# A change to a kernel

A Trainium2 kernel in Tile for eight cores. Each change is traced through the code before it is run; then its result is given, and at the end why.

## The inputs

From the reference program:

~~~python
kernel_name = 'mk_perceiver_d1_seqx_r4_1ae3d5'
~~~

The reference program's inputs, by name, type and shape, before any split over the cores:

~~~text
x: bfloat16 [2, 64, 256]
ctx_1024: bfloat16 [2, 1024, 256]
L0_xattn_Wq: bfloat16 [256, 1024]
L0_xattn_Wkv: bfloat16 [256, 2048]
L0_xattn_null_key: bfloat16 [64]
L0_xattn_null_value: bfloat16 [64]
L0_xattn_Wout: bfloat16 [1024, 256]
L0_xattn_bout: bfloat16 [256]
L0_attn_Wq: bfloat16 [256, 256]
L0_attn_Wk: bfloat16 [256, 256]
L0_attn_Wv: bfloat16 [256, 512]
L0_attn_Wg: bfloat16 [256, 512]
L0_attn_Wgk1: bfloat16 [256, 16]
L0_attn_Wgk2: bfloat16 [16, 256]
L0_attn_bgk2: bfloat16 [256]
L0_attn_Wo: bfloat16 [512, 256]
L0_attn_g_norm_weight: bfloat16 [128]
L0_ffn_wg: bfloat16 [256, 8]
L0_ffn_fc1_w: bfloat16 [8, 1024, 256]
L0_ffn_fc1_b: bfloat16 [8, 1024]
L0_ffn_fc2_w: bfloat16 [8, 1024, 256]
L0_ffn_fc2_b: bfloat16 [8, 256]
L0_ffn_ln_gamma: bfloat16 [256]
L0_ffn_ln_beta: bfloat16 [256]
~~~

## The kernel

This version passes the check below.

~~~python
import math
import ml_dtypes
import numpy as np
from concourse import bass, mybir
BF = mybir.dt.bfloat16
F32 = mybir.dt.float32
ACT = mybir.ActivationFunctionType
ALU = mybir.AluOpType
AX = mybir.AxisListType
STAGE = 0
HEAD4 = ("core_a", "core_b")
ALL8 = ("core_a", "core_b", "hbm")
def input_shard_spec():
    return {
        "ctx_1024": ("hbm", None, None),
        "L0_xattn_Wq": (None, HEAD4),
        "L0_attn_Wq": (None, HEAD4),
        "L0_attn_Wk": (None, HEAD4),
        "L0_attn_Wv": (None, HEAD4),
        "L0_attn_Wg": (None, HEAD4),
        "L0_attn_Wgk2": (None, HEAD4),
        "L0_attn_bgk2": (HEAD4,),
        "L0_ffn_fc1_w": (ALL8, None, None),
        "L0_ffn_fc1_b": (ALL8, None),
        "L0_ffn_fc2_w": (ALL8, None, None),
        "L0_ffn_fc2_b": (ALL8, None),
    }
def _constants():
    eye = np.eye(128)
    cols = {}
    parts = []
    pos = 0
    def add(name, a):
        nonlocal pos
        full = np.zeros((128, a.shape[1]))
        full[: a.shape[0]] = a
        cols[name] = (pos, pos + a.shape[1])
        parts.append(full)
        pos += a.shape[1]
    add("ident", eye)
    half = np.arange(128) // 64
    add("block", (half[:, None] == half[None, :]).astype(float))
    add("eye2", np.concatenate([np.eye(64), np.eye(64)], 0))
    t = np.arange(128)
    add("tri", (t[:, None] < t[None, :]).astype(float))
    t = np.arange(64)
    spans, masks = [], []
    for hs in (32, 16, 8, 4, 2, 1):
        mid = t // (2 * hs) * (2 * hs) + hs
        u, tt, mm = t[:, None], t[None, :], mid[None, :]
        left = (tt < mm) & (u > tt) & (u < mm)
        right = (tt >= mm) & (u >= mm) & (u <= tt)
        spans.append((left | right).astype(float))
        same = (t[:, None] // (2 * hs)) == (t[None, :] // (2 * hs))
        masks.append((same & (t[:, None] < mid[:, None]) & (t[None, :] >= mid[None, :])) * 0.125)
    add("spans", np.concatenate(spans, 1))
    diag = np.eye(64) * 0.0625
    add("masks", np.concatenate([np.concatenate(masks[:3] + [diag], 1), np.concatenate(masks[3:] + [diag], 1)], 0))
    add("iota8", np.tile(np.arange(8.0), (128, 1)))
    return np.concatenate(parts, 1).astype(ml_dtypes.bfloat16), cols
def kernel(tc, ins, outs):
    engines = {mybir.EngineType.PE, mybir.EngineType.Activation, mybir.EngineType.DVE}
    with tc.manual_schedule(engines=engines):
        _kernel(tc, {k: v[:] for k, v in ins.items()}, outs[0][:])
def _kernel(tc, ins, out):
    nc = tc.nc
    groups = [list(range(8))]
    PE, V, S, P, SP = nc.tensor, nc.vector, nc.scalar, nc.gpsimd, nc.sync
    const_np, ccols = _constants()
    const_d = nc.inline_tensor(const_np, name="consts")
    NCONST = const_np.shape[1]
    with tc.sbuf_pool(name="sb", bufs=1) as sb:
        def T(name, shape, dt=BF):
            return sb.tile(shape, dt, name=name)
        ctx = T("ctx", [128, 8, 256])
        x = T("x", [128, 256])
        idt = T("idt", [128, 128])
        cs1 = T("cs1", [128, 192])
        cst = T("cst", [128, NCONST - 320])
        wq = T("wq", [128, 2, 256])
        wk = T("wk", [128, 2, 256])
        wv = T("wv", [128, 2, 256])
        wout = T("wout", [128, 8, 256])
        nv = T("nv", [128, 128])
        nk = T("nk", [128, 1])
        aq = T("aq", [128, 2, 64])
        ak = T("ak", [128, 2, 64])
        av = T("av", [128, 2, 128])
        ag = T("ag", [128, 2, 128])
        gk1 = T("gk1", [128, 2, 16])
        gk2 = T("gk2", [16, 64])
        wo = T("wo", [128, 4, 256])
        gnw = T("gnw", [128, 1])
        f1 = T("f1", [128, 8, 256])
        f2 = T("f2", [128, 8, 256])
        wg = T("wg", [128, 2, 8])
        bout = T("bout", [1, 256])
        bgk = T("bgk", [1, 64])
        b1 = T("b1", [1, 1024])
        b2 = T("b2", [1, 256])
        gamma = T("gamma", [128, 256])
        beta = T("beta", [128, 256])
        pid_sp = nc.sync.partition_id()
        pid_v = nc.vector.partition_id()
        ctx_v = ins["ctx_1024"].rearrange("b (p c) d -> (b p) c d", p=128)
        chunk2 = lambda w: w.rearrange("(c p) n -> p c n", p=128)
        row = lambda a: a.rearrange("(o d) -> o d", o=1)
        col = lambda a: a.rearrange("(d o) -> d o", o=1)
        wkv = chunk2(ins["L0_xattn_Wkv"])
        off = (pid_sp // 2) * 256
        SP.dma_start(out=x[:], in_=ins["x"].rearrange("b t d -> (b t) d"))
        SP.dma_start(out=idt[:], in_=const_d[:, 0:128])
        SP.dma_start(out=ctx[:, 0:4], in_=ctx_v[:, 0:4])
        SP.dma_start(out=ctx[:, 4:8], in_=ctx_v[:, 4:8])
        SP.dma_start(out=wk[:], in_=wkv[:, :, bass.ds(off, 256)])
        SP.dma_start(out=wq[:], in_=chunk2(ins["L0_xattn_Wq"]))
        SP.dma_start(out=wv[:], in_=wkv[:, :, bass.ds(off + 1024, 256)])
        SP.dma_start(out=cs1[:], in_=const_d[:, 128:320])
        P.dma_start(out=nk[0:64], in_=col(ins["L0_xattn_null_key"]))
        P.dma_start(out=nk[64:128], in_=col(ins["L0_xattn_null_key"]))
        for j in range(2):
            P.dma_start(out=nv[:, 64 * j : 64 * j + 64], in_=row(ins["L0_xattn_null_value"]).to_broadcast((128, 64)))
        P.dma_start(out=gk1[:], in_=chunk2(ins["L0_attn_Wgk1"]))
        P.dma_start(out=gk2[:], in_=ins["L0_attn_Wgk2"])
        P.dma_start(out=bout[:], in_=row(ins["L0_xattn_bout"]))
        P.dma_start(out=bgk[:], in_=row(ins["L0_attn_bgk2"]))
        SP.dma_start(out=f1[:], in_=ins["L0_ffn_fc1_w"].rearrange("e (p c) d -> (e p) c d", p=128))
        SP.dma_start(out=wout[:], in_=chunk2(ins["L0_xattn_Wout"]))
        SP.dma_start(out=cst[:], in_=const_d[:, 320:])
        SP.dma_start(out=wg[:], in_=chunk2(ins["L0_ffn_wg"]))
        SP.dma_start(out=ak[:], in_=chunk2(ins["L0_attn_Wk"]))
        SP.dma_start(out=aq[:], in_=chunk2(ins["L0_attn_Wq"]))
        SP.dma_start(out=ag[:], in_=chunk2(ins["L0_attn_Wg"]))
        SP.dma_start(out=av[:], in_=chunk2(ins["L0_attn_Wv"]))
        SP.dma_start(out=gnw[:], in_=col(ins["L0_attn_g_norm_weight"]))
        SP.dma_start(out=wo[:], in_=chunk2(ins["L0_attn_Wo"]))
        SP.dma_start(out=b1[:], in_=ins["L0_ffn_fc1_b"])
        SP.dma_start(out=b2[:], in_=ins["L0_ffn_fc2_b"])
        SP.dma_start(out=f2[:], in_=ins["L0_ffn_fc2_w"].rearrange("e (p c) d -> (e p) c d", p=128))
        SP.dma_start(out=gamma[:], in_=row(ins["L0_ffn_ln_gamma"]).to_broadcast((128, 256)))
        SP.dma_start(out=beta[:], in_=row(ins["L0_ffn_ln_beta"]).to_broadcast((128, 256)))
        C = lambda n: cst[:, ccols[n][0] - 320 : ccols[n][1] - 320]
        ident = idt[:]
        tri = C("tri")
        block, eye2 = cs1[:, 0:128], cs1[:, 128:192]
        spans = C("spans")[0:64]
        masks = C("masks").rearrange("p (i t) -> p i t", i=4)
        iota8 = C("iota8")
        S.preload_act_table_set("abs_reciprocal_sqrt_and_small")
        warm = T("warm", [128, 512])
        V.memset(warm[:], 0.0)
        ones_t, nones_t, mean_t = T("ones_t", [128, 128]), T("nones_t", [128, 128]), T("mean_t", [128, 128])
        eps5 = T("eps5", [128, 1], F32)
        V.memset(eps5[:], 1e-5)
        V.memset(ones_t[:], 1.0)
        V.memset(nones_t[:], -1.0)
        V.memset(mean_t[:], 1.0 / 128)
        ones, nones, mean, ones1 = ones_t[:], nones_t[:], mean_t[:], ones_t[0:1]
        qbd = T("qbd", [128, 2, 128])
        V.memset(qbd[:], 0.0)
        def stats(src, name):
            st = T(name + "_st", [128, 6], F32)
            mv = T(name + "_mv", [128, 2], F32)
            V.bn_stats(out=st[:], in_=src)
            V.bn_aggr(out=mv[:], in_=st[:])
            return mv
        def act_rstd(mv, name):
            rs = T(name + "_rs", [128, 1], F32)
            S.activation(rs[:], mv[:, 1:2], ACT.Abs_reciprocal_sqrt, bias=eps5[:])
            return rs
        mine1 = [T(f"mine1{p}", [128, 64]) for p in range(2)]
        every1 = [T(f"every1{p}", [128, 8, 64]) for p in range(2)]
        mine2 = T("mine2", [128, 64])
        every2 = T("every2", [128, 8, 64])
        mine3 = [T(f"mine3{j}", [128, 128]) for j in range(2)]
        every3 = [T(f"every3{j}", [128, 8, 128]) for j in range(2)]
        with tc.psum_pool(name="p1", bufs=1) as p1:
            w1 = lambda name, shape, dt=F32: p1.tile(shape, dt, name=name, tag="w", bufs=3)
            s1 = lambda name, shape, dt=F32: p1.tile(shape, dt, name=name, tag="s", bufs=4)
            wu_cur = [p1.tile([128, 512], F32, name="wu")]
            def fill(n, cols=512):
                for i in range(n):
                    PE.matmul(wu_cur[0][:, 0:cols], warm[:, 0:128], warm[:, 0:cols], start=True, stop=True)
            fill(4)
            fill(1, 256)
            mv0 = stats(x[:], "ln0")
            rs0 = act_rstd(mv0, "ln0")
            S.preload_act_table_set("exp_and_others")
            nkt = T("nkt", [128, 1])
            S.activation(nkt[:], nk[:], ACT.Tanh)
            blockf = T("blockf", [128, 128], F32)
            P.tensor_copy(blockf[:], block)
            ctxT = T("ctxT", [128, 2, 8, 128])
            kT = T("kT", [128, 2, 1024])
            def ctx_tr(h):
                for d in range(2):
                    t_ps = s1("ctxT_ps", [128, 4, 128], BF)
                    for c in range(4):
                        PE.transpose(t_ps[:, c, :], ctx[:, 4 * h + c, 128 * d : 128 * d + 128], ident)
                    V.tensor_copy(ctxT[:, d, 4 * h : 4 * h + 4], t_ps[:])
            def k_proj(p, h):
                k_ps = w1("k_ps", [128, 512])
                for d in range(2):
                    PE.matmul(k_ps[:], wk[:, d, 128 * p : 128 * p + 128], ctxT[:, d, 4 * h : 4 * h + 4, :], start=d == 0, stop=d == 1)
                S.activation(kT[:, p, 512 * h : 512 * h + 512], k_ps[:], ACT.Tanh)
            selb = T("selb", [128, 64])
            V.tensor_copy(selb[:], idt[:, bass.ds((pid_v % 2) * 64, 64)])
            selr0 = T("selr0", [128, 64])
            selm0 = T("selm0", [128, 64])
            V.tensor_scalar(out=selr0[:], in0=selb[:], scalar1=rs0[:], scalar2=None, op0=ALU.mult)
            V.tensor_scalar(out=selm0[:], in0=selb[:], scalar1=mv0[:, 0:1], scalar2=rs0[:], op0=ALU.mult, op1=ALU.mult)
            ctx_tr(0)
            q_ps = w1("q_ps", [128, 512])
            for d in range(2):
                PE.matmul(q_ps[:, 64 * d : 64 * d + 64], x[:, 128 * d : 128 * d + 128], selr0[:], start=True, stop=False)
                PE.matmul(q_ps[:, 64 * d : 64 * d + 64], nones, selm0[:], start=False, stop=True)
            xnT0 = T("xnT0", [128, 2, 64])
            V.tensor_copy(xnT0[:].rearrange("p a t -> p (a t)"), q_ps[:, 0:128])
            ctx_tr(1)
            for p in range(2):
                for d in range(2):
                    PE.matmul(q_ps[:, 128 + 64 * p : 192 + 64 * p], wq[:, d, 128 * p : 128 * p + 128], xnT0[:, d, :], start=d == 0, stop=d == 1)
            for j in range(2):
                sl = slice(64 * j, 64 * j + 64)
                S.activation(qbd[sl, :, sl], q_ps[sl, 128:256].rearrange("p (a q) -> p a q", a=2), ACT.Tanh)
            k_proj(0, 0)
            k_proj(0, 1)
            k_proj(1, 0)
            mx = T("mx", [128, 2, 2], F32)
            nm = T("nm", [128, 2], F32)
            nb = T("nb", [128, 2], F32)
            ncol = T("ncol", [128, 2], F32)
            pexp = T("pexp", [128, 2, 8, 128])
            PT = T("PT", [128, 2, 8, 128])
            v_sb = T("v_sb", [128, 8, 128])
            cT = T("cT", [128, 2, 128])
            acc = T("acc", [128, 2, 2], F32)
            pn = T("pn", [128, 2], F32)
            rd = T("rd", [128, 2], F32)
            dg = T("dg", [128, 2, 64], F32)
            dgn = T("dgn", [128, 2, 128])
            rdr = T("rdr", [128, 2, 64], F32)
            s_ps = {}
            def score(p, h):
                t_ = s_ps[p, h] = s1("s_ps", [128, 512])
                PE.matmul(t_[:], qbd[:, p, :], kT[:, p, 512 * h : 512 * h + 512], start=True, stop=True)
                V.tensor_reduce(out=mx[:, p, h : h + 1], in_=t_[:], axis=AX.X, op=ALU.max)
            def row_max(p):
                V.tensor_scalar(out=nm[:, p : p + 1], in0=mx[:, p, 0:1], scalar1=mx[:, p, 1:2], scalar2=ncol[:, p : p + 1], op0=ALU.max, op1=ALU.max)
                V.tensor_scalar(out=nb[:, p : p + 1], in0=nm[:, p : p + 1], scalar1=-0.125, scalar2=None, op0=ALU.mult)
            def exp_half(p, h):
                S.activation(pexp[:, p, 4 * h : 4 * h + 4].rearrange("p c j -> p (c j)"), s_ps[p, h][:], ACT.Exp, scale=0.125, bias=nb[:, p : p + 1], accum_out=acc[:, p, h : h + 1])
            def v_proj(i):
                t_ = w1("v_ps", [128, 4, 128])
                for k in range(4):
                    for d in range(2):
                        PE.matmul(t_[:, k, :], ctxT[:, d, 4 * i + k, :], wv[:, d, 128:256], start=d == 0, stop=d == 1)
                S.copy(v_sb[:, 4 * i : 4 * i + 4], t_[:])
            def c_half(h, c_ps):
                for d in range(2):
                    for c in range(4 * h, 4 * h + 4):
                        PE.matmul(c_ps[:, d, :], ctx[:, c, 128 * d : 128 * d + 128], PT[:, 0, c, :], start=c + d == 0, stop=c == 7, skip_group_check=True)
            def p_tr(p, h):
                t_ = w1("pT_ps", [128, 4, 128], BF)
                for c in range(4):
                    PE.transpose(t_[:, c, :], pexp[:, p, 4 * h + c, :], ident)
                return t_
            def p_cp(p, h, t_):
                V.tensor_copy(PT[:, p, 4 * h : 4 * h + 4], t_[:])
            def p_tr_split(p, h):
                for k in range(2):
                    t_ = w1("pT_ps", [128, 2, 128], BF)
                    for c in range(2):
                        PE.transpose(t_[:, c, :], pexp[:, p, 4 * h + 2 * k + c, :], ident)
                    dst = PT[:, p, 4 * h + 2 * k : 4 * h + 2 * k + 2]
                    (S.copy if k else V.tensor_copy)(dst, t_[:])
            def null_exp(p):
                S.activation(pn[:, p : p + 1], ncol[:, p : p + 1], ACT.Exp, scale=0.125, bias=nb[:, p : p + 1])
                P.tensor_scalar(out=dgn[:, p], in0=ident, scalar1=pn[:, p : p + 1], scalar2=None, op0=ALU.mult)
            def den_sum(p):
                V.tensor_scalar(out=rd[:, p : p + 1], in0=acc[:, p, 0:1], scalar1=acc[:, p, 1:2], scalar2=pn[:, p : p + 1], op0=ALU.add, op1=ALU.add)
            def den_rec(p):
                V.reciprocal(rd[:, p : p + 1], rd[:, p : p + 1])
            def den_diag(p):
                V.tensor_scalar(out=dg[:, p], in0=eye2, scalar1=rd[:, p : p + 1], scalar2=None, op0=ALU.mult)
            def o_null(p, o_ps):
                PE.matmul(o_ps[:], nv[:], dgn[:, p], start=False, stop=True, skip_group_check=True)
            def o_half(h, o_ps):
                for c in range(4 * h, 4 * h + 4):
                    PE.matmul(o_ps[:], v_sb[:, c, :], PT[:, 1, c, :], start=c == 0, stop=False, skip_group_check=True)
            def r_rep(p):
                r_ps = s1("r_ps", [128, 64])
                PE.matmul(r_ps[:], blockf[:], dg[:, p], start=True, stop=True)
                S.copy(rdr[:, p], r_ps[:])
            def o_done(p, o_ps):
                for j in range(2):
                    sl = slice(64 * j, 64 * j + 64)
                    V.tensor_tensor(out=mine1[p][sl, :], in0=o_ps[sl, sl], in1=rdr[sl, p], op=ALU.mult)
            score(0, 0)
            k_proj(1, 1)
            n_ps = w1("n_ps", [128, 2])
            for p in range(2):
                PE.matmul(n_ps[:, p : p + 1], qbd[:, p, :], nkt[:], start=True, stop=True)
            S.copy(ncol[:], n_ps[:])
            score(0, 1)
            v_proj(0)
            score(1, 0)
            row_max(0)
            score(1, 1)
            v_proj(1)
            exp_half(0, 0)
            exp_half(0, 1)
            null_exp(0)
            row_max(1)
            exp_half(1, 0)
            exp_half(1, 1)
            null_exp(1)
            c_ps, o0_ps = s1("c_ps", [128, 2, 128]), s1("o_ps", [128, 128])
            o1_ps = w1("o_ps", [128, 128])
            p_cp(0, 0, p_tr(0, 0))
            p_cp(0, 1, p_tr(0, 1))
            den_sum(0)
            c_half(0, c_ps)
            den_rec(0)
            p_cp(1, 0, p_tr(1, 0))
            c_half(1, c_ps)
            S.copy(cT[:], c_ps[:])
            den_diag(0)
            den_sum(1)
            den_rec(1)
            p_tr_split(1, 1)
            den_diag(1)
            r_rep(0)
            o_half(0, o1_ps)
            for d in range(2):
                PE.matmul(o0_ps[:], wv[:, d, 0:128], cT[:, d, :], start=d == 0, stop=False, skip_group_check=True)
            o_null(0, o0_ps)
            r_rep(1)
            o_half(1, o1_ps)
            o_null(1, o1_ps)
            o_done(0, o0_ps)
            o_done(1, o1_ps)
            with tc.collective(replica_groups=groups, shared_outs=[every1[0][:], every1[1][:]], sems=2) as cc:
                inc = []
                for p in range(2):
                    inc.append(cc.remote_dma_broadcast_einops(every1[p][:], mine1[p][:], remote_sem=cc.sems[p], repeat="R p t -> S p R t"))
                for p in range(2):
                    cc.wait_inc(cc.sems[p], inc[p], acquire=[every1[p][:]])
            S.preload_act_table_set("abs_reciprocal_sqrt_and_small")
        with tc.psum_pool(name="p2", bufs=1, reuse_waits="tile") as p2:
            bank = lambda name, shape, dt=F32: p2.tile(shape, dt, name=name, tag="bank", bufs=6)
            wu_cur[0] = p2.tile([128, 512], F32, name="wu2")
            xacc = p2.tile([128, 256], F32, name="xacc", tag="xacc", bufs=1)
            PE.matmul(xacc[:], ident, x[:], start=True, stop=False, skip_group_check=True)
            PE.matmul(xacc[:], ones1, bout[:], start=False, stop=False, skip_group_check=True)
            g_ps = bank("g_ps", [16, 2, 128], BF)
            for d in range(2):
                PE.transpose(g_ps[:, d, :], gk1[:, d, :], ident)
            gk1T = T("gk1T", [16, 2, 128])
            V.tensor_copy(gk1T[:], g_ps[:])
            cs_ps = bank("cs_ps", [128, 8])
            for d in range(2):
                PE.matmul(cs_ps[:], ones, wg[:, d, :], start=d == 0, stop=d == 1)
            f1T = T("f1T", [128, 2, 8, 128])
            def f1_tr(d):
                t_ps = bank("f1T_ps", [128, 8, 128], BF)
                for c in range(8):
                    PE.transpose(t_ps[:, c, :], f1[:, c, 128 * d : 128 * d + 128], ident)
                return t_ps
            def f1_cp(d, t_ps):
                for i in range(2):
                    V.tensor_copy(f1T[:, d, 4 * i : 4 * i + 4], t_ps[:, 4 * i : 4 * i + 4])
            f1_cp(0, f1_tr(0))
            gw_ps = bank("gw_ps", [128, 2, 64])
            for d in range(2):
                PE.matmul(gw_ps[:, d, :], gk1T[:, d, :], gk2[:], start=True, stop=True)
            wgk = T("wgk", [128, 2, 64])
            V.tensor_copy(wgk[:], gw_ps[:])
            pidf = T("pidf", [128, 1], F32)
            V.tensor_copy(pidf[:], iota8[:, bass.ds(pid_v, 1)])
            cs = T("cs", [128, 8], F32)
            V.tensor_copy(cs[:], cs_ps[:])
            fill(1)
            for p in range(2):
                for g in range(4):
                    PE.matmul(xacc[:], every1[p][:, 2 * g : 2 * g + 2, :], wout[:, 2 * g + p, :], start=False, stop=p == 1 and g == 3, skip_group_check=True)
            if STAGE == 1:
                o_sb = T("o_sb", [128, 256])
                V.tensor_copy(o_sb[:], xacc[:])
                SP.dma_start(out=out.rearrange("b t d -> (b t) d"), in_=o_sb[:])
                return
            f1_ps = f1_tr(1)
            fill(3)
            mv1 = stats(xacc[:], "ln1")
            x1b = T("x1b", [128, 256])
            S.copy(x1b[:], xacc[:])
            rs1 = act_rstd(mv1, "ln1")
            S.preload_act_table_set("natural_log_exp_and_others")
            selr = T("selr", [128, 64])
            selm = T("selm", [128, 64])
            V.tensor_scalar(out=selr[:], in0=selb[:], scalar1=rs1[:], scalar2=None, op0=ALU.mult)
            V.tensor_scalar(out=selm[:], in0=selb[:], scalar1=mv1[:, 0:1], scalar2=rs1[:], op0=ALU.mult, op1=ALU.mult)
            xT_ps = bank("xT_ps", [128, 2, 64])
            for d in range(2):
                PE.matmul(xT_ps[:, d, :], x1b[:, 128 * d : 128 * d + 128], selr[:], start=True, stop=False)
                PE.matmul(xT_ps[:, d, :], nones, selm[:], start=False, stop=True)
            xnT1 = T("xnT1", [128, 2, 2, 64])
            V.tensor_copy(xnT1[:, :, 0, :], xT_ps[:])
            S.copy(xnT1[:, :, 1, :], xT_ps[:])
            f1_cp(1, f1_ps)
            fill(1)
            z_ps = bank("z_ps", [64, 64])
            PE.matmul(z_ps[:], ones1[:, 0:64], bgk[:], start=True, stop=False)
            for d in range(2):
                PE.matmul(z_ps[:], xnT1[:, d, 0, :], wgk[:, d, :], start=False, stop=d == 1)
            qk_ps = bank("qk_ps", [128, 2, 64])
            for i, w in enumerate((ak, aq)):
                for d in range(2):
                    for r in range(2):
                        PE.matmul(qk_ps[64 * r : 64 * r + 64, i, :], w[:, d, :], xnT1[:, d, 0, :], start=d == 0, stop=d == 1, skip_group_check=True)
            gt_ps = bank("gt_ps", [128, 64])
            for d in range(2):
                PE.matmul(gt_ps[:], ag[:, d, :], xnT1[:, d, 0, :], start=d == 0, stop=d == 1)
            v_ps = bank("v_ps", [128, 128])
            for d in range(2):
                PE.matmul(v_ps[:], xnT1[:, d], av[:, d, :], start=d == 0, stop=d == 1)
            za = T("za", [64, 64], F32)
            zm = T("zm", [64, 64])
            ez = T("ez", [64, 64], F32)
            lsp = T("lsp", [64, 64])
            S.activation(za[:], z_ps[:], ACT.Abs)
            V.tensor_scalar(out=zm[:], in0=z_ps[:], scalar1=0.0, scalar2=-1.0, op0=ALU.min, op1=ALU.mult)
            S.activation(ez[:], za[:], ACT.Exp, scale=-1.0)
            S.activation(lsp[:], ez[:], ACT.Ln, bias=1.0)
            d_ps = bank("d_ps", [128, 192])
            for i, w in enumerate((zm, lsp)):
                for r in range(2):
                    PE.matmul(d_ps[64 * r : 64 * r + 64, :], w[:], spans[:, 192 * r : 192 * r + 192], start=i == 0, stop=i == 1, skip_group_check=True)
            fill(3)
            KQ = T("KQ", [128, 2, 4, 64])
            KE, QE = KQ[:, 0], KQ[:, 1]
            V.tensor_copy(KQ[:, :, 3, :], qk_ps[:])
            ge = T("ge", [128, 64], F32)
            gg = T("gg", [128, 64], F32)
            gate = T("gate", [128, 64], F32)
            E = T("E", [128, 3, 64])
            S.activation(E[:].rearrange("p i t -> p (i t)"), d_ps[:], ACT.Exp, scale=-1.0 / 16.0)
            V.tensor_tensor(out=KQ[:, :, 0:3, :], in0=E[:].rearrange("p (a i) t -> p a i t", a=1).to_broadcast((128, 2, 3, 64)), in1=KQ[:, :, 3:4, :].to_broadcast((128, 2, 3, 64)), op=ALU.mult)
            vr = T("vr", [128, 128])
            S.copy(vr[:], v_ps[:])
            S.activation(ge[:], gt_ps[:], ACT.Exp, scale=-1.0)
            S.preload_act_table_set("abs_reciprocal_sqrt_and_small")
            a_ps = bank("a_ps", [128, 4, 64])
            for i in (3, 0, 1, 2):
                for r in range(2):
                    sl = slice(64 * r, 64 * r + 64)
                    PE.matmul(a_ps[sl, i, :], KE[sl, i, :], QE[sl, i, :], start=True, stop=True)
            fill(2)
            am = T("am", [128, 4, 64])
            V.tensor_tensor(out=am[:], in0=a_ps[:], in1=masks, op=ALU.mult)
            oT_ps = bank("oT_ps", [128, 64])
            for i in range(4):
                PE.matmul(oT_ps[:], vr[:], am[:, i, :], start=i == 0, stop=i == 3)
            V.tensor_scalar(out=gg[:], in0=gt_ps[:], scalar1=gnw[:], scalar2=None, op0=ALU.mult)
            V.tensor_scalar(out=ge[:], in0=ge[:], scalar1=1.0, scalar2=None, op0=ALU.add)
            V.reciprocal(ge[:], ge[:])
            V.tensor_tensor(out=gate[:], in0=gg[:], in1=ge[:], op=ALU.mult)
            fill(1, 256)
            sq = T("sq", [128, 64])
            S.activation(sq[:], oT_ps[:], ACT.Square)
            ms_ps = bank("ms_ps", [128, 64])
            PE.matmul(ms_ps[:], mean, sq[:], start=True, stop=True)
            og = T("og", [128, 64], F32)
            V.tensor_tensor(out=og[:], in0=oT_ps[:], in1=gate[:], op=ALU.mult)
            rms = T("rms", [128, 64], F32)
            S.activation(rms[:], ms_ps[:], ACT.Abs_reciprocal_sqrt, bias=eps5[:])
            V.tensor_tensor(out=mine2[:], in0=og[:], in1=rms[:], op=ALU.mult)
            with tc.collective(replica_groups=groups, shared_outs=[every2[:]], sems=1) as cc:
                (recv,) = cc.sems
                inc = cc.remote_dma_broadcast_einops(every2[:], mine2[:], remote_sem=recv, repeat="R p t -> S p R t")
                cc.wait_inc(recv, inc, acquire=[every2[:]])
            b1v = b1[:].rearrange("o (p c) -> o c p", c=8)
            h_ps = []
            for half in range(2):
                t_ = bank("h_ps", [128, 4, 128])
                h_ps.append(t_)
                for i in range(4):
                    PE.matmul(t_[:, i, :], b1v[:, 4 * half + i, :], ones1, start=i == 0, stop=False, skip_group_check=True)
            y_ps = []
            for j in range(2):
                t_ = bank("y_ps", [128, 128])
                y_ps.append(t_)
                PE.matmul(t_[:], ones1, b2[:, 128 * j : 128 * j + 128], start=True, stop=False, skip_group_check=True)
            fill(3)
            for c in range(4):
                PE.matmul(xacc[:], every2[:, 2 * c : 2 * c + 2, :], wo[:, c, :], start=False, stop=c == 3, skip_group_check=True)
            if STAGE == 2:
                o_sb = T("o_sb", [128, 256])
                V.tensor_copy(o_sb[:], xacc[:])
                SP.dma_start(out=out.rearrange("b t d -> (b t) d"), in_=o_sb[:])
                return
            mv2 = stats(xacc[:], "ln2")
            fill(3)
            x2h = T("x2h", [128, 256])
            S.copy(x2h[:], xacc[:])
            rs2 = act_rstd(mv2, "ln2")
            S.preload_act_table_set("silu_and_others")
            x2l = T("x2l", [128, 256])
            V.tensor_tensor(out=x2l[:], in0=xacc[:], in1=x2h[:], op=ALU.subtract)
            xr_ps = bank("xr_ps", [128, 2, 2, 128], BF)
            for i, src in enumerate((x2h, x2l)):
                for d in range(2):
                    PE.transpose(xr_ps[:, i, d, :], src[:, 128 * d : 128 * d + 128], ident)
            dr = T("dr", [128, 128])
            dm = T("dm", [128, 128])
            V.tensor_scalar(out=dr[:], in0=ident, scalar1=rs2[:], scalar2=None, op0=ALU.mult)
            V.tensor_scalar(out=dm[:], in0=ident, scalar1=mv2[:, 0:1], scalar2=rs2[:], op0=ALU.mult, op1=ALU.mult)
            nmr = T("nmr", [128, 1], F32)
            V.tensor_scalar(out=nmr[:], in0=mv2[:, 0:1], scalar1=rs2[:], scalar2=-1.0, op0=ALU.mult, op1=ALU.mult)
            xn_ps = bank("xn_ps", [128, 2, 128])
            for d in range(2):
                PE.matmul(xn_ps[:, d, :], x2h[:, 128 * d : 128 * d + 128], dr[:], start=True, stop=False)
                PE.matmul(xn_ps[:, d, :], nones, dm[:], start=False, stop=True)
            xrT = T("xrT", [128, 2, 2, 128])
            V.tensor_copy(xrT[:], xr_ps[:])
            lg_ps = bank("lg_ps", [128, 8])
            for i in range(2):
                for d in range(2):
                    PE.matmul(lg_ps[:], xrT[:, i, d, :], wg[:, d, :], start=i + d == 0, stop=i + d == 2)
            xnT2 = T("xnT2", [128, 2, 128])
            V.tensor_copy(xnT2[:], xn_ps[:])
            hs = T("hs", [128, 8, 128])
            def fc1(half):
                for i in range(4):
                    for d in range(2):
                        PE.matmul(h_ps[half][:, i, :], f1T[:, d, 4 * half + i, :], xnT2[:, d, :], start=False, stop=d == 1, skip_group_check=True)
            def silu(half):
                S.activation(hs[:, 4 * half : 4 * half + 4], h_ps[half][:], ACT.Silu)
            fc1(0)
            fc1(1)
            lg = T("lg", [128, 8], F32)
            V.scalar_tensor_tensor(out=lg[:], in0=cs[:], scalar=mv2[:, 0:1], in1=lg_ps[:], op0=ALU.mult, op1=ALU.subtract, reverse1=True)
            m8 = T("m8", [128, 8], F32)
            i8 = T("i8", [128, 8], mybir.dt.uint32)
            V.max(out=m8[:], in_=lg[:])
            hd = T("hd", [128, 8], F32)
            V.tensor_scalar(out=hd[:], in0=m8[:], scalar1=m8[:, 0:1], scalar2=rs2[:], op0=ALU.subtract, op1=ALU.mult)
            V.max_index(i8[:], m8[:], lg[:])
            th = T("th", [128, 8], F32)
            S.activation(th[:], hd[:], ACT.Tanh, scale=0.5)
            silu(0)
            silu(1)
            xn2 = T("xn2", [128, 256], F32)
            xhi = T("xhi", [128, 256])
            S.activation(xn2[:], xacc[:], ACT.Identity, scale=rs2[:], bias=nmr[:])
            S.copy(xhi[:], xn2[:])
            S.preload_act_table_set("abs_reciprocal_sqrt_and_small")
            mk = T("mk", [128, 2])
            V.tensor_scalar(out=mk[:], in0=i8[:, 0:2], scalar1=pidf[:], scalar2=None, op0=ALU.is_equal)
            loc_ps = bank("loc_ps", [128, 2])
            PE.matmul(loc_ps[:], tri, mk[:], start=True, stop=False, skip_group_check=True)
            PE.matmul(loc_ps[:, 1:2], ones, mk[:, 0:1], start=False, stop=True, skip_group_check=True)
            n8 = T("n8", [128, 8], F32)
            es = T("es", [128, 8], F32)
            Z = T("Z", [128, 1], F32)
            s2 = T("s2", [128, 1], F32)
            kp = T("kp", [128, 2], F32)
            wk_ = T("wk_", [128, 2], F32)
            wtok = T("wtok", [128, 1], F32)
            V.tensor_scalar(out=n8[:], in0=th[:], scalar1=-1.0, scalar2=1.0, op0=ALU.mult, op1=ALU.add)
            V.reciprocal(n8[:], n8[:])
            V.scalar_tensor_tensor(out=kp[:], in0=loc_ps[:], scalar=40.0, in1=mk[:], op0=ALU.is_lt, op1=ALU.mult)
            V.scalar_tensor_tensor(out=es[:], in0=th[:], scalar=1.0, in1=n8[:], op0=ALU.add, op1=ALU.mult)
            V.tensor_reduce(out=Z[:], in_=es[:], axis=AX.X, op=ALU.add)
            V.tensor_tensor(out=s2[:], in0=es[:, 0:1], in1=es[:, 1:2], op=ALU.add)
            V.tensor_tensor(out=wk_[:], in0=kp[:], in1=es[:, 0:2], op=ALU.mult)
            V.scalar_tensor_tensor(out=s2[:], in0=Z[:], scalar=1.1920929e-07, in1=s2[:], op0=ALU.mult, op1=ALU.max)
            V.tensor_tensor(out=wtok[:], in0=wk_[:, 0:1], in1=wk_[:, 1:2], op=ALU.add)
            V.reciprocal(s2[:], s2[:])
            for j in range(2):
                for c in range(8):
                    PE.matmul(y_ps[j][:], hs[:, c, :], f2[:, c, 128 * j : 128 * j + 128], start=False, stop=c == 7, skip_group_check=True)
                V.tensor_scalar(out=mine3[j][:], in0=y_ps[j][:], scalar1=wtok[:], scalar2=s2[:], op0=ALU.mult, op1=ALU.mult)
            with tc.collective(replica_groups=groups, shared_outs=[every3[0][:], every3[1][:]], sems=2) as cc:
                inc = []
                for j in range(2):
                    inc.append(cc.remote_dma_broadcast_einops(every3[j][:], mine3[j][:], remote_sem=cc.sems[j], repeat="R p d -> S p R d"))
                for j in range(2):
                    cc.wait_inc(cc.sems[j], inc[j], acquire=[every3[j][:]])
            xlo = T("xlo", [128, 256])
            V.tensor_tensor(out=xlo[:], in0=xn2[:], in1=xhi[:], op=ALU.subtract)
            xb = T("xb", [128, 256], F32)
            V.tensor_tensor(out=xb[:], in0=xacc[:], in1=beta[:], op=ALU.add)
            r_ps = bank("r_ps", [128, 256])
            PE.matmul(r_ps[:], ident, xhi[:], start=True, stop=False, skip_group_check=True)
            fill(2)
            PE.matmul(r_ps[:], ident, xlo[:], start=False, stop=False, skip_group_check=True)
            fill(1)
            for j in range(2):
                for r in range(8):
                    PE.matmul(r_ps[:, 128 * j : 128 * j + 128], ident, every3[j][:, r, :], start=False, stop=r == 7, skip_group_check=True)
            mv3 = stats(r_ps[:], "ln3")
            gd = T("gd", [128, 256], F32)
            V.scalar_tensor_tensor(out=gd[:], in0=r_ps[:], scalar=mv3[:, 0:1], in1=gamma[:], op0=ALU.subtract, op1=ALU.mult)
            rs3 = act_rstd(mv3, "ln3")
            fin = T("fin", [128, 256])
            V.scalar_tensor_tensor(out=fin[:], in0=gd[:], scalar=rs3[:], in1=xb[:], op0=ALU.mult, op1=ALU.add)
            SP.dma_start(out=out.rearrange("b t d -> (b t) d"), in_=fin[:])
~~~

## The check

Each version is built for the chip and then run in the instruction-level simulator with its race detector on. The run must end, and the outputs must be finite and agree with the reference within bounds. A version can fail by a data race, a semaphore race, a deadlock, NaN or inf, wrong values, a read of memory that it has not written, or a refusal by the build. The simulator fills memory that was never written with NaN and refuses most reads of bytes that still belong to an earlier tile. Tile gives a tile its slot at its first write; tiles of one tag take their slots in the order in which the code first writes them, while other ready work may be reordered; a deadlock over slots is found when the kernel is built.

## Change 1, to the kernel above

~~~diff
--- before.py
+++ after.py
@@ -164,6 +164,8 @@
             V.bn_stats(out=st[:], in_=src)
             V.bn_aggr(out=mv[:], in_=st[:])
             return mv
+        def bc(t_, n):
+            return t_[:].rearrange("p (a t) -> p a t", a=1).to_broadcast((128, 2, n))
         def act_rstd(mv, name):
             rs = T(name + "_rs", [128, 1], F32)
             S.activation(rs[:], mv[:, 1:2], ACT.Abs_reciprocal_sqrt, bias=eps5[:])
@@ -398,15 +400,18 @@
             S.preload_act_table_set("natural_log_exp_and_others")
             selr = T("selr", [128, 64])
             selm = T("selm", [128, 64])
+            V.tensor_scalar(out=selm[:], in0=selb[:], scalar1=mv1[:, 0:1], scalar2=None, op0=ALU.mult)
             V.tensor_scalar(out=selr[:], in0=selb[:], scalar1=rs1[:], scalar2=None, op0=ALU.mult)
-            V.tensor_scalar(out=selm[:], in0=selb[:], scalar1=mv1[:, 0:1], scalar2=rs1[:], op0=ALU.mult, op1=ALU.mult)
-            xT_ps = bank("xT_ps", [128, 2, 64])
-            for d in range(2):
-                PE.matmul(xT_ps[:, d, :], x1b[:, 128 * d : 128 * d + 128], selr[:], start=True, stop=False)
-                PE.matmul(xT_ps[:, d, :], nones, selm[:], start=False, stop=True)
+            xT_ps = bank("xT_ps", [128, 3, 64])
+            for d in range(2):
+                PE.matmul(xT_ps[:, d, :], x1b[:, 128 * d : 128 * d + 128], selb[:], start=d == 0, stop=False, skip_group_check=True)
+            PE.matmul(xT_ps[:, 0:2, :], nones, bc(selm, 64), start=False, stop=True, skip_group_check=True)
+            PE.matmul(xT_ps[:, 2, :], ones, selr[:], start=True, stop=True, skip_group_check=True)
             xnT1 = T("xnT1", [128, 2, 2, 64])
-            V.tensor_copy(xnT1[:, :, 0, :], xT_ps[:])
-            S.copy(xnT1[:, :, 1, :], xT_ps[:])
+            xc1 = T("xc1", [128, 2, 64], F32)
+            V.tensor_copy(xc1[:], xT_ps[:, 0:2, :])
+            for i in range(2):
+                V.tensor_tensor(out=xnT1[:, :, i, :], in0=xc1[:], in1=xT_ps[:, 2:3, :].to_broadcast((128, 2, 64)), op=ALU.mult)
             f1_cp(1, f1_ps)
             fill(1)
             z_ps = bank("z_ps", [64, 64])
@@ -444,11 +449,14 @@
             gg = T("gg", [128, 64], F32)
             gate = T("gate", [128, 64], F32)
             E = T("E", [128, 3, 64])
+            S.activation(ge[:], gt_ps[:], ACT.Exp, scale=-1.0)
+            S.activation(ge[:], ge[:], ACT.Ln, bias=1.0)
+            V.tensor_scalar(out=gg[:], in0=gt_ps[:], scalar1=gnw[:], scalar2=None, op0=ALU.mult)
             S.activation(E[:].rearrange("p i t -> p (i t)"), d_ps[:], ACT.Exp, scale=-1.0 / 16.0)
             V.tensor_tensor(out=KQ[:, :, 0:3, :], in0=E[:].rearrange("p (a i) t -> p a i t", a=1).to_broadcast((128, 2, 3, 64)), in1=KQ[:, :, 3:4, :].to_broadcast((128, 2, 3, 64)), op=ALU.mult)
             vr = T("vr", [128, 128])
+            S.activation(ge[:], ge[:], ACT.Exp, scale=-1.0)
             S.copy(vr[:], v_ps[:])
-            S.activation(ge[:], gt_ps[:], ACT.Exp, scale=-1.0)
             S.preload_act_table_set("abs_reciprocal_sqrt_and_small")
             a_ps = bank("a_ps", [128, 4, 64])
             for i in (3, 0, 1, 2):
@@ -461,9 +469,6 @@
             oT_ps = bank("oT_ps", [128, 64])
             for i in range(4):
                 PE.matmul(oT_ps[:], vr[:], am[:, i, :], start=i == 0, stop=i == 3)
-            V.tensor_scalar(out=gg[:], in0=gt_ps[:], scalar1=gnw[:], scalar2=None, op0=ALU.mult)
-            V.tensor_scalar(out=ge[:], in0=ge[:], scalar1=1.0, scalar2=None, op0=ALU.add)
-            V.reciprocal(ge[:], ge[:])
             V.tensor_tensor(out=gate[:], in0=gg[:], in1=ge[:], op=ALU.mult)
             fill(1, 256)
             sq = T("sq", [128, 64])
@@ -486,11 +491,9 @@
                 h_ps.append(t_)
                 for i in range(4):
                     PE.matmul(t_[:, i, :], b1v[:, 4 * half + i, :], ones1, start=i == 0, stop=False, skip_group_check=True)
-            y_ps = []
-            for j in range(2):
-                t_ = bank("y_ps", [128, 128])
-                y_ps.append(t_)
-                PE.matmul(t_[:], ones1, b2[:, 128 * j : 128 * j + 128], start=True, stop=False, skip_group_check=True)
+            yb = bank("y_ps", [128, 256])
+            y_ps = [yb[:, 0:128], yb[:, 128:256]]
+            PE.matmul(yb[:], ones1, b2[:], start=True, stop=False, skip_group_check=True)
             fill(3)
             for c in range(4):
                 PE.matmul(xacc[:], every2[:, 2 * c : 2 * c + 2, :], wo[:, c, :], start=False, stop=c == 3, skip_group_check=True)
@@ -504,31 +507,36 @@
             x2h = T("x2h", [128, 256])
             S.copy(x2h[:], xacc[:])
             rs2 = act_rstd(mv2, "ln2")
-            S.preload_act_table_set("silu_and_others")
+            dm = T("dm", [128, 128])
+            V.tensor_scalar(out=dm[:], in0=ident, scalar1=mv2[:, 0:1], scalar2=None, op0=ALU.mult)
             x2l = T("x2l", [128, 256])
             V.tensor_tensor(out=x2l[:], in0=xacc[:], in1=x2h[:], op=ALU.subtract)
             xr_ps = bank("xr_ps", [128, 2, 2, 128], BF)
-            for i, src in enumerate((x2h, x2l)):
-                for d in range(2):
-                    PE.transpose(xr_ps[:, i, d, :], src[:, 128 * d : 128 * d + 128], ident)
+            xrT = T("xrT", [128, 2, 2, 128])
+            xn_ps = bank("xn_ps", [128, 3, 128])
+            for d in range(2):
+                PE.matmul(xn_ps[:, d, :], x2h[:, 128 * d : 128 * d + 128], ident, start=d == 0, stop=False, skip_group_check=True)
+            PE.matmul(xn_ps[:, 0:2, :], nones, bc(dm, 128), start=False, stop=True, skip_group_check=True)
+            xc2 = T("xc2", [128, 2, 128], F32)
+            S.copy(xc2[:], xn_ps[:, 0:2, :])
+            for d in range(2):
+                PE.transpose(xr_ps[:, 0, d, :], x2h[:, 128 * d : 128 * d + 128], ident)
+            S.copy(xrT[:, 0], xr_ps[:, 0])
+            S.preload_act_table_set("silu_and_others")
+            for d in range(2):
+                PE.transpose(xr_ps[:, 1, d, :], x2l[:, 128 * d : 128 * d + 128], ident)
             dr = T("dr", [128, 128])
-            dm = T("dm", [128, 128])
             V.tensor_scalar(out=dr[:], in0=ident, scalar1=rs2[:], scalar2=None, op0=ALU.mult)
-            V.tensor_scalar(out=dm[:], in0=ident, scalar1=mv2[:, 0:1], scalar2=rs2[:], op0=ALU.mult, op1=ALU.mult)
-            nmr = T("nmr", [128, 1], F32)
-            V.tensor_scalar(out=nmr[:], in0=mv2[:, 0:1], scalar1=rs2[:], scalar2=-1.0, op0=ALU.mult, op1=ALU.mult)
-            xn_ps = bank("xn_ps", [128, 2, 128])
-            for d in range(2):
-                PE.matmul(xn_ps[:, d, :], x2h[:, 128 * d : 128 * d + 128], dr[:], start=True, stop=False)
-                PE.matmul(xn_ps[:, d, :], nones, dm[:], start=False, stop=True)
-            xrT = T("xrT", [128, 2, 2, 128])
-            V.tensor_copy(xrT[:], xr_ps[:])
-            lg_ps = bank("lg_ps", [128, 8])
+            PE.matmul(xn_ps[:, 2, :], ones, dr[:], start=True, stop=True, skip_group_check=True)
+            xnT2 = T("xnT2", [128, 2, 128])
+            V.tensor_tensor(out=xnT2[:], in0=xc2[:], in1=xn_ps[:, 2:3, :].to_broadcast((128, 2, 128)), op=ALU.mult)
+            V.tensor_copy(xrT[:, 1], xr_ps[:, 1])
+            rt_ps = bank("rt_ps", [128, 16])
+            lg_ps, loc_ps = rt_ps[:, 0:8], rt_ps[:, 8:10]
             for i in range(2):
                 for d in range(2):
-                    PE.matmul(lg_ps[:], xrT[:, i, d, :], wg[:, d, :], start=i + d == 0, stop=i + d == 2)
-            xnT2 = T("xnT2", [128, 2, 128])
-            V.tensor_copy(xnT2[:], xn_ps[:])
+                    PE.matmul(lg_ps, xrT[:, i, d, :], wg[:, d, :], start=i + d == 0, stop=i + d == 2, skip_group_check=True)
+            nmr = T("nmr", [128, 1], F32)
             hs = T("hs", [128, 8, 128])
             def fc1(half):
                 for i in range(4):
@@ -539,12 +547,13 @@
             fc1(0)
             fc1(1)
             lg = T("lg", [128, 8], F32)
-            V.scalar_tensor_tensor(out=lg[:], in0=cs[:], scalar=mv2[:, 0:1], in1=lg_ps[:], op0=ALU.mult, op1=ALU.subtract, reverse1=True)
+            V.scalar_tensor_tensor(out=lg[:], in0=cs[:], scalar=mv2[:, 0:1], in1=lg_ps, op0=ALU.mult, op1=ALU.subtract, reverse1=True)
             m8 = T("m8", [128, 8], F32)
             i8 = T("i8", [128, 8], mybir.dt.uint32)
             V.max(out=m8[:], in_=lg[:])
             hd = T("hd", [128, 8], F32)
             V.tensor_scalar(out=hd[:], in0=m8[:], scalar1=m8[:, 0:1], scalar2=rs2[:], op0=ALU.subtract, op1=ALU.mult)
+            V.tensor_scalar(out=nmr[:], in0=mv2[:, 0:1], scalar1=rs2[:], scalar2=-1.0, op0=ALU.mult, op1=ALU.mult)
             V.max_index(i8[:], m8[:], lg[:])
             th = T("th", [128, 8], F32)
             S.activation(th[:], hd[:], ACT.Tanh, scale=0.5)
@@ -557,8 +566,7 @@
             S.preload_act_table_set("abs_reciprocal_sqrt_and_small")
             mk = T("mk", [128, 2])
             V.tensor_scalar(out=mk[:], in0=i8[:, 0:2], scalar1=pidf[:], scalar2=None, op0=ALU.is_equal)
-            loc_ps = bank("loc_ps", [128, 2])
-            PE.matmul(loc_ps[:], tri, mk[:], start=True, stop=False, skip_group_check=True)
+            PE.matmul(loc_ps, tri, mk[:], start=True, stop=False, skip_group_check=True)
             PE.matmul(loc_ps[:, 1:2], ones, mk[:, 0:1], start=False, stop=True, skip_group_check=True)
             n8 = T("n8", [128, 8], F32)
             es = T("es", [128, 8], F32)
@@ -569,7 +577,7 @@
             wtok = T("wtok", [128, 1], F32)
             V.tensor_scalar(out=n8[:], in0=th[:], scalar1=-1.0, scalar2=1.0, op0=ALU.mult, op1=ALU.add)
             V.reciprocal(n8[:], n8[:])
-            V.scalar_tensor_tensor(out=kp[:], in0=loc_ps[:], scalar=40.0, in1=mk[:], op0=ALU.is_lt, op1=ALU.mult)
+            V.scalar_tensor_tensor(out=kp[:], in0=loc_ps, scalar=40.0, in1=mk[:], op0=ALU.is_lt, op1=ALU.mult)
             V.scalar_tensor_tensor(out=es[:], in0=th[:], scalar=1.0, in1=n8[:], op0=ALU.add, op1=ALU.mult)
             V.tensor_reduce(out=Z[:], in_=es[:], axis=AX.X, op=ALU.add)
             V.tensor_tensor(out=s2[:], in0=es[:, 0:1], in1=es[:, 1:2], op=ALU.add)
@@ -579,8 +587,8 @@
             V.reciprocal(s2[:], s2[:])
             for j in range(2):
                 for c in range(8):
-                    PE.matmul(y_ps[j][:], hs[:, c, :], f2[:, c, 128 * j : 128 * j + 128], start=False, stop=c == 7, skip_group_check=True)
-                V.tensor_scalar(out=mine3[j][:], in0=y_ps[j][:], scalar1=wtok[:], scalar2=s2[:], op0=ALU.mult, op1=ALU.mult)
+                    PE.matmul(y_ps[j], hs[:, c, :], f2[:, c, 128 * j : 128 * j + 128], start=False, stop=c == 7, skip_group_check=True)
+                V.tensor_scalar(out=mine3[j][:], in0=y_ps[j], scalar1=wtok[:], scalar2=s2[:], op0=ALU.mult, op1=ALU.mult)
             with tc.collective(replica_groups=groups, shared_outs=[every3[0][:], every3[1][:]], sems=2) as cc:
                 inc = []
                 for j in range(2):
~~~

### Trace

1. The hunks in order.
 - `bc(t_, n)`: a view of a [128, n] tile as [128, 2, n] with step 0 in the middle.
 - ln1: `selm` = selb·mean, without rs1. `xT_ps` grows to [128,3,64] fp32 (768 bytes, one bank). `xc1` is a new SBUF tile, and two `tensor_tensor` calls write `xnT1`.
 - Gate: `ge` becomes Exp, Ln(1+·), Exp(−·). `gg` moves earlier, and the reciprocal goes.
 - `y_ps`: two "bank" tiles become one [128,256] tile `yb`, with one bias matmul.
 - ln2: `dm` loses rs2, `xn_ps` becomes [128,3,128], `xc2` is new, the transposes are split, and `lg_ps` and `loc_ps` share `rt_ps`.
 - `nmr` moves after `hd`; the later uses lose their `[:]`.

2. ln1 matmuls. Does `start=d == 0` give right sums?
 - Trip d=0 writes columns 0–63 with start. By the Trainium skill's PSUM page this clears the bits of the whole bank on all four quadrants and sets those of columns 0–63.
 - Trip d=1 writes columns 64–127 without start. The bits are clear, so it overwrites.
 - The `nones` matmul covers columns 0–127 with start=False. All bits are set, so it adds −Σ_k selm[k,t] = −mean[t'] for the selected token. Both d get the same subtraction, since `bc` repeats `selm`.
 - `PE.matmul(xT_ps[:, 2, :], ones, selr[:], start=True, ...)` then clears the bank's bits, not its data. No later matmul adds to columns 0–127, so the sums stay.
 - Its result is rs of the selected token on every partition. The product (x−mean)·rs is what the old code formed.

3. Can the `xc1` read collide with the column-2 matmul in the bank?
 - `V.tensor_copy(xc1[:], xT_ps[:, 0:2, :])` is written after the column-2 matmul, and both touch one tile. Tile serializes accesses of two engines to one bank within a tensor. VectorE then waits for the TensorE write, so no collision arises.
 - Does `tensor_tensor` take two PSUM inputs? `in0=xc1[:]` is SBUF fp32 and `in1` is PSUM with step 0, so only one is PSUM, which is legal.
 - The output `xnT1[:, :, i, :]` is [128,2,64] and matches. Both i halves are written before `v_ps` reads `xnT1[:, d]`.

4. Precision in ln1.
 - `selb` is an exact 0/1 matrix, so x1b passes exactly. `selm` rounds the mean to bf16, as before up to the rs factor.
 - `selr` holds bf16 rs, as before. The error class is unchanged.

5. Moving operand `bc(selm, 64)`: dims [128,2,64], 128 columns, step 0 in a free dim. Output `xT_ps[:, 0:2, :]` is [128,2,64]. The partition comes from dim 0 alone. `selm` is a bf16 tile with `t_[:]` rearranged "p (a t) -> p a t", a=1, then broadcast, the form already applied to E. For TensorE's moving operand a step of 0 is an ordinary element step on a read, and the Trainium skill states no restriction against it.

6. Gate.
 - The old result was gg/(1+exp(−g)). The new one is exp(−ln(1+exp(−g))), the same number.
 - Active set: `preload_act_table_set("natural_log_exp_and_others")` precedes, and Exp and Ln share it. The last Exp stands before the next preload, and so does `S.copy(vr)`.
 - In-place `ge` is fp32 [128,64] on one engine, ordered by Tile's dependencies. Overflow needs −g above 88; the old line exponentiated the same value.
 - `gg` reads `gt_ps` and `gnw`. `gt_ps` was written by the `ag` matmuls and `gnw` by DMA, both earlier. ACT and DVE reads of one bank are serialized by the tracker.

7. PSUM slots of tag "bank", 6 bufs; "wu2" and "xacc" make 8 banks.
 - Old order around here: g, cs, f1T0, gw, f1T1, xT, z, qk, gt, v, d, a, oT, ms, h0, h1, y0, y1, xr, xn, lg, loc, r.
 - New order from h0: h0, h1, y, xr, xn, rt, r. Under rotation the first six sit in six slots, and r takes h0's slot.
 - In the earlier part the count and order are unchanged. Under rotation the reuse distance is 6: a (12th) follows xT (6th), oT follows z, ms follows qk, h0 follows gt, h1 follows v, y follows d, xr follows a, xn follows oT, rt follows ms.
 - h0 after gt: gt's last reader is now the moved `gg`, earlier than before. xn after oT: oT's last reader is `og`, before collective 2. rt after ms: read by `rms`, earlier too.
 - Under rotation r follows h0: h0's last reader is `silu(0)`, well before. With free-slot choice, y's and xr's releases only help. No cycle appears.

8. Open groups in shared banks: `yb`.
 - The bias matmul starts all 256 columns once. `y_ps[0]` then adds without start on columns 0–127 and `y_ps[1]` on 128–255, with no start between, so both accumulate.
 - The read for j=0, `V.tensor_scalar(... in0=y_ps[0])`, lies in the bank where the j=1 matmuls write. Same tile, so the tracker orders matmul j=1 after that read. It costs time only. `mine3[0]` does not wait on j=1, so no loop of waits.
 - `b2[:]` is [1,256] with `ones1` [1,128]: output [128,256], legal.

9. `rt_ps`.
 - lg: start at i+d==0, then adds; `stop=i + d == 2` occurs only at i=1,d=1. Sum complete.
 - `lg` is read by `V.scalar_tensor_tensor` before mk exists, since mk depends on `max_index` of lg. `loc_ps` then starts with a bank-wide clear, leaving data. Its second matmul adds to column 9 (bit set). lg is not added to afterwards. Columns 10–15 are never read.

10. ln2 matmuls.
 - x2h against `ident`, d=0 with start, d=1 without onto clear bits: overwrite. `nones` with `bc(dm,128)`, 256 columns, adds −mean.
 - `xc2` is read by `S.copy` before the column-2 `dr` matmul in code order; that matmul waits on the read by the tracker and clears only bits. `xnT2` = xc2·rs; in0 SBUF, in1 PSUM column block [128,2,128]. Each lane f sees rs of token f: `ones`ᵀ·dr gives rs[t] in column t. Right.
 - `dm` from `mv2[:, 0:1]`, written by stats. fine.

11. `xr_ps` split: transposes 0,d then `S.copy(xrT[:, 0], xr_ps[:, 0])`, then 1,d, then the V copy. A bf16 transpose clears bits only, so `xr_ps[:, 0]` data stays. [128,2,2,128] bf16 is 1 KiB. Shapes match; `xr_ps` is written d=0,1 for each i before reading.
 - The ScalarE stream: `rs2`, `S.copy(xc2)`, `S.copy(xrT)`, then the silu preload; copy is in every set. With manual order, does any ScalarE step wait on a later one? `xc2` needs only `x2h`, `dm` and TensorE. `xr_ps[:,1]` needs `x2l` from VectorE, which needs x2h. TensorE's `dr` matmul needs VectorE `dr`, needing rs2, earlier. VectorE: dm, x2l, dr, xnT2 (needs xc2 and the `dr` matmul), `xrT[:,1]`. No cycle.

12. `nmr` is now written after `hd`, and its reader `S.activation(xn2...)` comes after silu, later in the code. Written first, so the order holds. `skip_group_check=True` is set on the mixed-start groups; in ln1 all matmuls carry it too.
 - fc1 reads `xnT2`, written above. `lg_ps` lacking `[:]` is a sliced view, as are `y_ps[j]` and `loc_ps`.

13. Weighing. No read lacks a writer, no slot waits on itself, and the values are algebraically the old ones. Routing uses hi/lo x2 and mv2 as before. The riskiest new access is the partial-start accumulation with a broadcast moving operand in `xn_ps`; it closes because `start=d == 0` leaves bits clear for d=1 and no sum is open when `dr` clears the bank. Remaining doubt lies with the builder's acceptance of the step-0 moving operand. The forecast is a pass.

Verdict before the run: it passes the check (chance of passing: 83 in 100).

### Result

The version passed the check.

## Why change 1 passed

A near version read memory that it had not written, or went out of bounds:

~~~text
concourse.bass_interp.WorkerFailure: Worker process crashed during simulation: 1 (exit code 1), 2 (exit code 1), 3 (exit code 1), 4 (exit code 1), 5 (exit code 1), 6 (exit code 1), 7 (exit code 1), 8 (exit code 1)
Worker 1 raised RuntimeError: Attempt to read data for sbuf tensor nmr_636 (id: 112) accessed memory that's uninitialized
(The other workers' errors are in this exception's `raised`, and on stderr.)
~~~

From that version to this one:

~~~diff
--- before.py
+++ after.py
@@ -554,4 +554,5 @@
             hd = T("hd", [128, 8], F32)
             V.tensor_scalar(out=hd[:], in0=m8[:], scalar1=m8[:, 0:1], scalar2=rs2[:], op0=ALU.subtract, op1=ALU.mult)
+            V.tensor_scalar(out=nmr[:], in0=mv2[:, 0:1], scalar1=rs2[:], scalar2=-1.0, op0=ALU.mult, op1=ALU.mult)
             V.max_index(i8[:], m8[:], lg[:])
             th = T("th", [128, 8], F32)
@@ -565,5 +566,4 @@
             S.preload_act_table_set("abs_reciprocal_sqrt_and_small")
             mk = T("mk", [128, 2])
-            V.tensor_scalar(out=nmr[:], in0=mv2[:, 0:1], scalar1=rs2[:], scalar2=-1.0, op0=ALU.mult, op1=ALU.mult)
             V.tensor_scalar(out=mk[:], in0=i8[:, 0:2], scalar1=pidf[:], scalar2=None, op0=ALU.is_equal)
             PE.matmul(loc_ps, tri, mk[:], start=True, stop=False, skip_group_check=True)
~~~

The place that could most easily have broken is `nmr`. Change 1 takes its write out of the early ln2 block and leaves only `nmr = T("nmr", [128, 1], F32)` there. Its one reader is `S.activation(xn2[:], xacc[:], ACT.Identity, scale=rs2[:], bias=nmr[:])`, which stands after `silu(1)`. The line that keeps it right is `V.tensor_scalar(out=nmr[:], in0=mv2[:, 0:1], scalar1=rs2[:], scalar2=-1.0, ...)`, placed after `hd` and before `V.max_index`. That is ahead of the reader in the code, so the read depends on this write and waits for it.

The near version has the same write after the `abs_reciprocal_sqrt_and_small` preload, beyond the reader. A dependency is taken from accesses already traced, so the read there had no writer to wait for. The message names it in worker 1's error: `nmr_636` "accessed memory that's uninitialized". All eight workers crashed; the other seven errors are not printed. The rule is the check's own: a version can fail by a read of memory that it has not written.

The other risks close as well. In `xT_ps` and `xn_ps` the d=1 matmul finds bits cleared by d=0 and overwrites, and the later start in column block 2 clears bits, not data, after the sums are complete. This is the skill's PSUM rule. `yb` is started once, and `lg` is finished before `loc_ps` starts in its bank.

The trace in hindsight. The forecast was right. Step 12 decided it: it places the `nmr` write before its reader, the point on which the near version failed. Step 7 is false in "h0, h1, y, xr, xn, rt, r" and in "xr follows a, xn follows oT": a slot is taken at the first write, and the matmuls into `xn_ps` stand before the first transpose into `xr_ps`, so xn follows a and xr follows oT. No cycle comes of it, since a and oT both have their last readers before collective 2. Its old order and its other distances recount correctly under rotation, with 16 tiles through h1 before the change's single y tile. Step 10 is false in "Each lane f sees rs of token f": every partition holds rs[t] in column t, as the rest of that sentence says. Its "`xc2` is read by `S.copy`" should say that `S.copy` reads `xn_ps` and writes `xc2`. Step 6 leaves the factor gg out of the new gate; it is `ge` that keeps its value. The run settles the doubt of step 13 over the step-0 moving operand: build and simulator took it. The chip is not run.

To carry over. When a change moves the write of a small tile such as a bias column down the code, find its first reader on any engine and check that the write still stands above that reader.
